# A change to a kernel

A Trainium2 kernel in raw Bass. Each change is traced through the code before it is run; then its result is given, and at the end why.

## The inputs

From the reference program:

~~~python
kernel_name = 'mk_seq_postln_d2_jaxref_r8_d3d2a6'
~~~

The reference program's inputs, by name, type and shape:

~~~text
L0_attn_x: float32 [2, 512, 512]
L0_attn_w_qkv: float32 [512, 768]
L0_attn_w_o: float32 [512, 512]
L0_ffn_bases: int8 [4, 512, 512]
L0_ffn_alphas: float32 [4, 512, 1]
L1_attn_in_proj_w: float32 [18560, 512]
L1_attn_conv_w: float32 [10240, 1, 4]
L1_attn_conv_b: float32 [10240]
L1_attn_dt_bias: float32 [128]
L1_attn_A_log: float32 [128]
L1_attn_D: float32 [128]
L1_attn_norm_w: float32 [8192]
L1_attn_out_w: float32 [512, 8192]
L1_ffn_base_W: float32 [512, 512]
L1_ffn_gate_W: float32 [28, 512]
L1_ffn_lora_A: float32 [28, 8, 512]
L1_ffn_lora_B: float32 [28, 512, 8]
~~~

## The kernel

This version passes the check below. Parts that the changes do not touch are left out, as marked.

~~~python
from contextlib import ExitStack
import numpy as np
import concourse.bass as bass
from concourse import mybir
F32 = mybir.dt.float32
F32R = mybir.dt.float32r
BF16 = mybir.dt.bfloat16
I8 = mybir.dt.int8
U32 = mybir.dt.uint32
ALU = mybir.AluOpType
ACT = mybir.ActivationFunctionType
AX_X = mybir.AxisListType.X
P = 128
SEQS, SEQ, DIM = 2, 512, 512
CHUNKS = SEQS * SEQ // P
CPS = SEQ // P
KT = DIM // P
EPS = 1e-5
HEADS, KV_HEADS, HD = 32, 8, 16
REP = HEADS // KV_HEADS
GROUP_COLS = (REP + 2) * HD
SCALE = HD ** -0.5
MASKED = -1e30
QUANT = 4
SSM_HEADS, HEAD_P, STATE, GROUPS, TAPS = 128, 64, 128, 8, 4
INNER = SSM_HEADS * HEAD_P
UNIT_HEADS = SSM_HEADS // GROUPS // 2
UNIT = UNIT_HEADS * HEAD_P
UT = UNIT // P
GROUP_W = INNER // GROUPS
STEPS = 2 * CHUNKS
SMALL = UT * (TAPS + 1) + UT
EXPERTS, RANK = 28, 8
LORA = EXPERTS * RANK
LORA_SCALE = 16 / RANK
SIDE = EXPERTS + LORA
class Named:
    def __init__(self, nc, ctx):
        self.nc, self.ctx = nc, ctx
    def sb(self, name, shape, dt=F32):
        return self.ctx.enter_context(self.nc.sbuf_tensor(name, shape, dt))
    def ps(self, name, shape, dt=F32):
        return self.ctx.enter_context(self.nc.psum_tensor(name, shape, dt))
    def sem(self, name):
        return self.ctx.enter_context(self.nc.semaphore(name))
def wait(eng, sem, value):
    if not (isinstance(value, int) and value <= 0):
        eng.wait_ge(sem, value)
def over(ap, n):
    p, a = ap.shape
    return ap.unsqueeze(2).to_broadcast([p, a, n])
def attention(nc, d, keep):
# ... lines 53 to 61 stand in the diff
        alphas = n.sb("alphas", [P, QUANT, DIM])
        wtmp = n.sb("wtmp", [P, DIM])
        ident_b = n.sb("ident_b", [P, P], BF16)
        mask_b = n.sb("mask_b", [P, P], BF16)
        prod = n.sb("rope_prod", [P, 4, CPS, REP + 1, HD // 2])
# ... lines 67 to 107 stand in the diff
                for b in range(SEQS):
                    sp.dma_start(xT[:, :, b * SEQ:(b + 1) * SEQ],
                                 d["xT"].rearrange("(k p) t -> p k t", p=P)[:, :, b * SEQ:(b + 1) * SEQ]).then_inc(in_x[b], 16)
                    if b == 0:
                        sp.dma_start(wqkv[:], d["wqkv"].rearrange("(k p) n -> p k n", p=P)).then_inc(in_w, 16)
                sp.dma_start(cos[:], d["cos"]).then_inc(in_tab, 16)
                sp.dma_start(sin[:], d["sin"]).then_inc(in_tab, 16)
                sp.dma_start(bases[:], d["bases"].rearrange("(k p) q o -> p k q o", p=P)).then_inc(in_q, 16)
                sp.dma_start(alphas[:].rearrange("p q o -> p (q o)"),
                             d["alphas"].to_broadcast([P, QUANT * DIM])).then_inc(in_q, 16)
            @block.tensor
            def _(pe):
                pe.wait_ge(in_w, 16)
                width = KV_HEADS * GROUP_COLS
                for c in range(CHUNKS):
                    if c % CPS == 0:
                        pe.wait_ge(in_x[c // CPS], 16)
                    if c >= 2:
# ... lines 126 to 226 stand in the diff
                done = 0
                for k in range(KT):
                    for q in range(QUANT):
                        dst = wq_t[:, k] if q == 0 else wtmp[:]
                        if done:
                            dve.wait_ge(weight, done)
                        dve.tensor_tensor(dst, alphas[:, q], bases[:, k, q], ALU.mult).then_inc(weight, 1)
                        done += 1
                        if q:
# ... lines 236 to 282 stand in the diff
                pool.memset(mask_b[:], 0.0).then_inc(consts, 1)
                pool.memset(one[:], 1.0).then_inc(consts, 1)
                pool.wait_ge(consts, 3)
                pool.affine_select(out=ident[:], in_=ident[:], compare_op=ALU.not_equal, fill=1.0, base=0,
# ... lines 287 to 334 stand in the diff
        attn, ident, wq_t, acc, xT = keep["attn"], keep["ident"], keep["wq_t"], keep["acc"], keep["xT"]
        cumT, dtT, lastB = keep["cumT"], keep["dtT"], keep["lastB"]
        x0 = n.sb("x0", [P, CHUNKS, DIM])
        wo = n.sb("w_o", [P, KT, DIM])
        x1 = n.sb("x1", [P, CHUNKS, DIM])
        aT = n.sb("srcT", [P, 2, KT, P])
        stats = n.sb("ln_stats", [P, 2, nc.vector.BN_STATS_DIM])
        mv = n.sb("ln_mv", [P, 2 * CHUNKS, 2])
        ve = n.sb("ln_ve", [P, 2 * CHUNKS])
        rstd = n.sb("ln_rstd", [P, 2 * CHUNKS])
        neg_half = n.sb("neg_half", [P, 1])
        w_dt = n.sb("w_dt", [P, KT, SSM_HEADS])
        head_small = n.sb("head_small", [P, 4])
        dt = n.sb("dt", [P, SEQS * SEQ])
        dabs = n.sb("dt_abs", [P, SEQS * SEQ])
        cum = n.sb("cum", [P, SEQS * SEQ])
        ones = n.sb("ones", [P, P])
        pT = n.ps("pT2", [P, 2, 512])
        pM = n.ps("pM2", [P, 2, 512])
        pD = n.ps("pD2", [P, 2, 512])
        in_x0, in_wo, in_dt, in_head = n.sem("in_x0"), n.sem("in_wo"), n.sem("in_dt"), n.sem("in_head")
        const2 = n.sem("const2")
        flipped, flip_out, mm_done, sum_done = n.sem("flipped"), n.sem("flip_out"), n.sem("mm_done"), n.sem("sum_done")
        stats_done, var_done, rstd_done, norm_done = n.sem("stats_done"), n.sem("var_done"), n.sem("rstd_done"), n.sem("norm2_done")
        dt_done, soft, scan = n.sem("dt_done"), n.sem("softplus_steps"), n.sem("decay_steps")
        th_done, th_out, to_dram, last_in = n.sem("th_done"), n.sem("th_out"), n.sem("to_dram"), n.sem("last_in")
        def source(stage, c, k):
            if stage == 0:
                b, cc = divmod(c, CPS)
                kv = b * KV_HEADS + 2 * k
                return attn[:, cc, kv:kv + 2, :].rearrange("p h n -> p (h n)")
            return (x1 if stage == 1 else acc)[:, c, k * P:(k + 1) * P]
        with nc.Block() as block:
            @block.sync
            def _(sp):
# ... lines 370 to 382 left out
                sp.dma_start(lastB[:].rearrange("p c h -> p (c h)"),
                             keep["last_dram"].rearrange("a c h -> a (c h)").to_broadcast([P, CHUNKS * SSM_HEADS])
# ... lines 385 to 387 left out
            def _(pe):
                fills = 0
                def flip(stage, c):
                    nonlocal fills
                    if stage:
                        pe.wait_ge(norm_done, (stage - 1) * CHUNKS + c + 1)
                    wait(pe, flip_out, fills - 1)
                    for k in range(KT):
                        last = pe.transpose(pT[:, fills % 2, k * P:(k + 1) * P], source(stage, c, k), ident[:])
                    last.then_inc(flipped, 1)
                    fills += 1
                def product(stage, c):
                    i = stage * CHUNKS + c
                    pe.wait_ge(flip_out, i + 1)
                    wait(pe, sum_done, i - 1)
                    w = wo if stage == 0 else wq_t
                    for k in range(KT):
                        last = pe.matmul(pM[:, i % 2], aT[:, i % 2, k], w[:, k], start=k == 0, stop=k == KT - 1)
                    last.then_inc(mm_done, 1)
# ... lines 407 to 417 left out
                for b in range(SEQS):
                    for k in range(KT):
                        last = pe.matmul(pD[:, b], w_dt[:, k], xT[:, k, b * SEQ:(b + 1) * SEQ],
                                         start=k == 0, stop=k == KT - 1)
                    last.then_inc(dt_done, 1)
                pe.wait_ge(scan, CHUNKS + 1)
                for i in range(2 * CHUNKS):
# ... lines 425 to 429 left out
                    src = (dt if i < CHUNKS else cum)[:, c * P:(c + 1) * P]
                    pe.transpose(pT[:, i % 2, 0:P], src, ident[:]).then_inc(th_done, 1)
            @block.scalar
            def _(act):
                for i in range(3 * CHUNKS):
                    act.wait_ge(flipped, i + 1)
                    src = pT[:, i % 2].rearrange("p (k t) -> p k t", k=KT)
                    if i < 2 * CHUNKS:
                        wait(act, mm_done, i - 1)
                        dst = aT[:, i % 2]
                    else:
                        c = i - 2 * CHUNKS
                        dst = xT[:, :, c * P:(c + 1) * P]
                    act.activation(dst, src, ACT.Copy).then_inc(flip_out, 1)
                act.wait_ge(in_head, 16)
                act.wait_ge(dt_done, SEQS)
                both = pD[:].rearrange("p b t -> p (b t)")
                act.activation(dt[:], both, ACT.Identity, bias=head_small[:, 0:1]).then_inc(soft, 1)
# ... lines 448 to 450 left out
                act.activation(dabs[:], dabs[:], ACT.Exp, scale=-1.0).then_inc(soft, 1)
                act.wait_ge(soft, 3)
                act.activation(dabs[:], dabs[:], ACT.Ln, bias=1.0).then_inc(soft, 1)
                act.activation(head_small[:, 2:3], head_small[:, 1:2], ACT.Exp).then_inc(soft, 1)
                for i in range(2 * CHUNKS):
                    act.wait_ge(th_done, i + 1)
                    act.activation((dtT if i < CHUNKS else cumT)[:, i % CHUNKS], pT[:, i % 2, 0:P],
                                   ACT.Copy).then_inc(th_out, 1)
            @block.vector
            def _(dve):
# ... lines 461 to 463 left out
                def residual(i):
                    stage, c = divmod(i, CHUNKS)
                    dst, res = (x1, x0) if stage == 0 else (acc, x1)
                    dve.wait_ge(mm_done, i + 1)
                    wait(dve, norm_done, i - CHUNKS + 1)
                    dve.tensor_tensor(dst[:, c], pM[:, i % 2], res[:, c], ALU.add).then_inc(sum_done, 1)
                    dve.wait_ge(sum_done, i + 1)
                    dve.bn_stats(stats[:, i % 2], dst[:, c]).then_inc(stats_done, 1)
# ... lines 472 to 474 left out
                    dve.tensor_scalar(ve[:, i:i + 1], mv[:, i, 1:2], EPS, None, ALU.add).then_inc(var_done, 1)
                def norm(i):
                    stage, c = divmod(i, CHUNKS)
                    dst = x1 if stage == 0 else acc
                    dve.wait_ge(rstd_done, i + 1)
                    dve.tensor_scalar(dst[:, c], dst[:, c], mv[:, i, 0:1], rstd[:, i:i + 1],
                                      ALU.subtract, ALU.mult).then_inc(norm_done, 1)
# ... lines 482 to 489 left out
                dve.scalar_tensor_tensor(dt[:], dt[:], 0.0, dabs[:], ALU.max, ALU.add).then_inc(scan, 1)
                dve.wait_ge(scan, 1)
                dve.tensor_scalar(dabs[:], dt[:], head_small[:, 2:3], -1.0, ALU.mult, ALU.mult).then_inc(stats_done, 1)
                dve.wait_ge(stats_done, 4 * CHUNKS + 1)
                dve.wait_ge(const2, 2)
                for c in range(CHUNKS):
                    cols = slice(c * P, (c + 1) * P)
                    dve.tensor_tensor_scan(cum[:, cols], ones[:], dabs[:, cols], 0.0, ALU.mult, ALU.add).then_inc(scan, 1)
# ... lines 498 to 503 left out
class Plan:
# ... lines 505 to 518 left out
    def events(self, g, k, last):
        fill = len(self.first) + self.fills * g + sum(len(e) for e in self.steps[:k])
        conv = len(self.first) + self.convs * g + sum(e[0] != "cb" for ev in self.steps[:k] for e in ev)
        out = []
        for e in self.steps[k]:
            if not (last and k >= CHUNKS + CPS):
                out.append((e, fill, conv))
            fill = fill + 1
            conv = conv + (e[0] != "cb")
        return out
    def emptied(self, g, k, i, sems):
        flat = [(kk, x) for kk, ev in enumerate(self.steps) for x in ev]
        p = sum(len(e) for e in self.steps[:k]) + i - 2
        if p < 0 and isinstance(g, int) and g == 0:
# ... lines 533 to 539 left out
    def parity(self, k, i):
        assert self.fills % 2 == 0
        return (len(self.first) + sum(len(e) for e in self.steps[:k]) + i) % 2
    def conv_parity(self, k, e):
        assert self.convs % 2 == 0
        at = [x for ev in self.steps[:k] for x in ev if x[0] != "cb"]
        return (len(self.first) + len(at) + [x for x in self.steps[k] if x[0] != "cb"].index(e)) % 2
    def ready(self, g, k, event):
        if isinstance(g, int) and g == 0 and k < 0:
            return self.first.index(event) + 1
# ... lines 550 to 552 left out
        flat = [(kk, x) for kk, ev in enumerate(self.steps) for x in ev if x[0] != "cb"]
        return count + flat.index((k, event)) + 1
PLAN = Plan()
def mixer(nc, d, keep):
    with ExitStack() as ctx:
        n = Named(nc, ctx)
        ident, acc, xT, cumT, dtT, lastB = (keep[k] for k in ("ident", "acc", "xT", "cumT", "dtT", "lastB"))
# ... lines 560 to 566 left out
        X = n.sb("x_channels", [P, UT, SEQS * SEQ])
        BC = n.sb("bc_channels", [P, 2, SEQS * SEQ])
# ... lines 569 to 574 left out
        exps = n.sb("group_exps", [P, 3, CHUNKS, 2 * UNIT_HEADS])
# ... lines 576 to 579 left out
        conv = n.sb("conv", [P, 2, SEQ])
# ... lines 581 to 594 left out
        both = n.sb("both_out", [P, DIM])
        p_gate, p_mix = n.ps("p_gate", [P, 512]), n.ps("p_mix", [P, 2, 512])
        p_out, p_intra, p_inter = n.ps("p_out", [P, 512]), n.ps("p_intra", [P, 512]), n.ps("p_inter", [P, 512])
        p_state, p_flip = n.ps("p_state", [P, 512]), n.ps("p_flip", [P, 512])
# ... lines 599 to 605 left out
        arg_done, exp_done, decay_done = n.sem("arg_done"), n.sem("decay_exp_done"), n.sem("decay_done")
# ... lines 607 to 622 left out
        PER_HALF = SEQS * (CPS - 1)
# ... lines 624 to 629 left out
        def flip_index(g, k, back):
            s = step(g, k)
            if back:
                return 2 * s + (1 if isinstance(s, int) and s == GROUPS * STEPS - 1 else 2)
            return 0 if isinstance(s, int) and s == 0 else 2 * s - 1
        def groups(eng, body):
            body(0, True, False)
            with eng.Fori(1, GROUPS - 1) as g:
                body(g, False, False)
            body(GROUPS - 1, False, True)
        def at(ap, g, ahead=0):
            i = g + ahead
            sub = ap[i:i + 1] if isinstance(i, int) else ap[bass.ds(i, 1)]
            return sub if len(sub.shape) == 2 else sub.rearrange("a p n -> (a p) n")
        with nc.Block() as block:
            @block.sync
            def _(sp):
                def gate_out(g, ahead, half):
                    sp.dma_start(wg[:, half].rearrange("p k n -> p (k n)"),
                                 at(d["w_gate"][:, half], g, ahead)).then_inc(in_gate[half], 16)
                    sp.dma_start(wo[:, half].rearrange("p k n -> p (k n)"),
                                 at(d["w_out"][:, half], g, ahead)).then_inc(in_out[half], 16)
                def channels(g, ahead, half):
                    sp.dma_start(wx[:, half].rearrange("p j k n -> p (j k n)"),
                                 at(d["w_x"][:, half], g, ahead)).then_inc(in_x[half], 16)
                    sp.dma_start(small[:, half], at(d["unit_small"][:, half], g, ahead)).then_inc(in_x[half], 16)
                def b_and_c(g, ahead):
                    sp.dma_start(wbc[:].rearrange("p j k n -> p (j k n)"), at(d["w_bc"], g, ahead)).then_inc(in_bc, 16)
                    sp.dma_start(small_bc[:].rearrange("p j n -> p (j n)"), at(d["bc_small"], g, ahead)).then_inc(in_bc, 16)
# ... lines 659 to 665 left out
                sp.dma_start(dB[:], d["skip"].to_broadcast([P, SSM_HEADS])).then_inc(in_skip, 16)
# ... lines 667 to 670 left out
                def group(g, first, last):
                    for k in range(STEPS):
                        half, c = divmod(k, CHUNKS)
                        s = step(g, k)
                        if c == 1:
                            wait(sp, out_done, s - 1)
# ... lines 677 to 691 left out
            def _(pe):
                freed = {"taps": taps, "cb": cb_done}
                def project(event, bank, half):
                    kind, j, b = event
                    w = wx[:, half, j] if kind == "x" else wbc[:, j]
                    for k in range(KT):
                        last = pe.matmul(p_mix[:, bank], w[:, k], xT[:, k, b * SEQ:(b + 1) * SEQ],
                                         start=k == 0, stop=k == KT - 1)
                    last.then_inc(mix_done, 1)
                pe.wait_ge(in_x[0], 32)
                for i, e in enumerate(PLAN.first):
                    if i == len(PLAN.first) - 3:
                        pe.wait_ge(in_bc, 32)
                    wait(pe, taps, (TAPS - 1) * (i - 1))
                    project(e, i % 2, 0)
                def flip_y(g, k):
# ... lines 708 to 710 left out
                    for j in range(UT):
                        last = pe.transpose(p_flip[:, j * P:(j + 1) * P], y[:, k % 2, j * P:(j + 1) * P], ident[:])
                    last.then_inc(flip_done, 1)
                def project_out(g, k):
# ... lines 715 to 718 left out
                    wait(pe, out_free, s)
                    for j in range(UT):
                        last = pe.matmul(p_out[:], yT[:, k % 2, j], wo[:, half, j], start=j == 0, stop=j == UT - 1)
                    last.then_inc(out_done, 1)
                def group(g, first, last):
                    for k in range(STEPS):
# ... lines 725 to 733 left out
                        wait(pe, flip_out, fi)
# ... lines 735 to 737 left out
                        if half == 0:
                            e, fill, _ = events[0]
                            bank = PLAN.parity(k, 0)
# ... lines 741 to 787 left out
            def _(act):
                def taps_of(event, half):
                    kind, j, _ = event
# ... lines 791 to 793 left out
                def last_tap(event, fill, index, bank, par, half):
# ... lines 795 to 797 left out
                    act.activation(conv[:, par], p_mix[:, bank], ACT.Identity, bias=w[:, TAPS:TAPS + 1],
                                   scale=w[:, TAPS - 1:TAPS]).then_inc(tap_first, 1)
                def activate(event, index, par):
                    kind, j, b = event
                    cols = slice(b * SEQ, (b + 1) * SEQ)
                    dst = X[:, j, cols] if kind == "x" else BC[:, j, cols]
# ... lines 804 to 812 left out
                def empty_y(g, k):
# ... lines 814 to 818 left out
                    act.activation(squares[:], y[:, k % 2], ACT.Square,
                                   accum_out=ssq[:, k // CHUNKS, k % CHUNKS:k % CHUNKS + 1]).then_inc(sq_done, 1)
# ... lines 821 to 858 left out
            def _(dve):
                dve.memset(neg_half[:], -0.5).then_inc(const3, 1)
                def run_taps(event, index, bank, par, half):
                    kind, j, _ = event
# ... lines 863 to 901 left out
                def group(g, first, last):
                    wait(dve, decay_done, step(g, 0))
                    wait(dve, xskip_done, step(g, 0))
                    if isinstance(g, int):
                        heads = slice(g * 2 * UNIT_HEADS, (g + 1) * 2 * UNIT_HEADS)
                    else:
                        heads = bass.ds(g * (2 * UNIT_HEADS), 2 * UNIT_HEADS)
# ... lines 909 to 1020 left out
        ident, x3 = keep["ident"], keep["acc"]
# ... lines 1022 to 1029 left out
        xT = n.sb("x3T", [P, 2, KT, P])
        side = n.sb("side", [P, 2, SIDE])
        top = n.sb("top8", [P, 2, 8])
# ... lines 1033 to 1038 left out
        pT = n.ps("pT4", [P, 2, 512])
        pB = n.ps("pB4", [P, 2, 512])
        pS = n.ps("pS4", [P, 2, 512])
# ... lines 1042 to 1109 left out
                def empty(c):
                    act.wait_ge(flipped, c + 1)
                    wait(act, base_done, c - 1)
                    act.activation(xT[:, c % 2], pT[:, c % 2].rearrange("p (k t) -> p k t", k=KT), ACT.Copy).then_inc(flip_out, 1)
                    act.wait_ge(side_done, c + 1)
                    wait(act, h_done, c - 1)
                    act.activation(side[:, c % 2], pS[:, c % 2, 0:SIDE], ACT.Copy).then_inc(side_out, 1)
                    act.wait_ge(pick_steps, PICK * c + 4)
                    act.activation(pick[:, c % 2, 3:4], pick[:, c % 2, 2:3], ACT.Exp).then_inc(gap_exp, 1)
# ... lines 1119 to 1190 left out
            "ident": n.sb("ident", [P, P]),
# ... lines 1192 to 1195 left out
            "xT": n.sb("xT", [P, KT, SEQS * SEQ]),
# ... lines 1197 to 1202 left out
            keep["attn"] = n0.sb("attn", [P, CPS, SEQS * KV_HEADS, REP * HD])
# ... lines 1204 to 1259 left out
~~~

## The check

Each version is built for the chip and then run in the instruction-level simulator with its race detector on. The run must end, and the outputs must be finite and agree with the reference within bounds. A version can fail by a data race, a semaphore race, a deadlock, NaN or inf, wrong values, a read of memory that it has not written, or a refusal by the build. The simulator fills memory that was never written with NaN and refuses most reads of bytes that still belong to an earlier tile.

## Change 1, to the kernel above

~~~diff
--- before.py
+++ after.py
@@ -53,9 +53,12 @@
     with ExitStack() as ctx:
         n = Named(nc, ctx)
         attn, ident, wq_t = keep["attn"], keep["ident"], keep["wq_t"]
+        ITS = SEQS * KV_HEADS
+        ROWS = 4 * HD
+        MAX_AT = 3 * HD
         xT = n.sb("xT0", [P, KT, SEQS * SEQ])
         wqkv = n.sb("wqkv", [P, KT, KV_HEADS * GROUP_COLS])
-        qkv = n.sb("qkv", [P, SEQS * KV_HEADS, CPS, GROUP_COLS])
+        qkv = n.sb("qkv", [P, ITS, CPS, GROUP_COLS])
         cos = n.sb("cos", [P, CPS, HD // 2])
         sin = n.sb("sin", [P, CPS, HD // 2])
         bases = n.sb("bases", [P, KT, QUANT, DIM], I8)
@@ -67,41 +70,66 @@
         one = n.sb("one", [P, 2, HD])
         q_rot = n.sb("q_rot", [P, CPS, REP, HD])
         k_rot = n.sb("k_rot", [P, CPS, HD])
-        qs = n.sb("q_split", [P, 2, CPS, REP, 2, 2, HD], F32R)
-        ks = n.sb("k_split", [P, 2, CPS, 4, 2, HD], F32R)
-        vs = n.sb("v_static", [P, 2, CPS, HD])
-        qT = n.sb("qT", [P, 2, REP // 2, SEQ], F32R)
+        qs = n.sb("q_split", [P, 2, CPS, REP, ROWS], F32R)
+        ks = n.sb("k_split", [P, 2, CPS, 2, ROWS], F32R)
+        vs = n.sb("v_one", [P, 2, CPS, HD + 1])
+        qT = n.sb("qT", [P, REP // 2, SEQ], F32R)
+        qmT = n.sb("qmT", [P, REP // 2, SEQ], F32R)
         kT = n.sb("kT", [P, 2, SEQ], F32R)
-        probs = n.sb("probs", [P, REP, SEQ])
-        probsT = n.sb("probsT", [P, 2, SEQ])
-        top = n.sb("row_max", [P, 2 * CPS, REP])
-        ntop = n.sb("neg_max", [P, 2 * CPS, REP])
-        total = n.sb("row_sum", [P, 2 * CPS, REP])
-        inv = n.sb("inv_sum", [P, 2 * CPS, REP])
-        pS = n.ps("pS", [P, REP, 512])
-        pT = n.ps("pT", [P, 2, 512])
-        pO = n.ps("pO", [P, 2, 512])
+        WIDE = P * CPS * (CPS + 1) // 2
+        probsT = n.sb("probsT", [P, 2, WIDE])
+        top = n.sb("row_max", [P, CPS, REP])
+        inv = n.sb("inv_sum", [P, CPS * REP])
+        pF = n.ps("pF", [P, 4, 512])
+        pK = n.ps("pK", [P, 3, 512])
+        pO = n.ps("pO", [P, 512])
         in_x = [n.sem(f"in_x{b}") for b in range(SEQS)]
         in_w, in_tab, in_q = n.sem("in_w"), n.sem("in_tab"), n.sem("in_q")
         consts, weight = n.sem("consts"), n.sem("weight_steps")
         proj_done, proj_out = n.sem("proj_done"), n.sem("proj_out")
         rope = n.sem("rope_steps")
-        s_done, max_done, nmax_done, exp_done = n.sem("s_done"), n.sem("max_done"), n.sem("nmax_done"), n.sem("exp_done")
-        t_done, t_act, t_dve = n.sem("t_done"), n.sem("t_evac_act"), n.sem("t_evac_dve")
-        pv_done, inv_done, norm_done = n.sem("pv_done"), n.sem("inv_done"), n.sem("norm_done")
-        ROPE = 13
-        FILLS = 3 + CPS * REP
-        PAIR = 2
-        def evac_of(fill):
-            if fill < 3:
-                return "dve", fill + 1
-            unit = fill - 3
-            return ("act", unit // 2 + 1) if unit % 2 == 0 else ("dve", 3 + unit // 2 + 1)
-        def wait_evac(eng, it, fill):
-            if fill < 0:
-                it, fill = it - 1, fill + FILLS
-            who, nth = evac_of(fill)
-            wait(eng, t_act if who == "act" else t_dve, it * (8 if who == "act" else 11) + nth)
+        f_done, f_act, f_dve = n.sem("fill_done"), n.sem("fill_out_act"), n.sem("fill_out_dve")
+        max_high, max_done = n.sem("max_high"), n.sem("max_done")
+        k_done, exp_done, pv_done = n.sem("key_scores"), n.sem("exp_done"), n.sem("pv_done")
+        inv_done, norm_done = n.sem("inv_done"), n.sem("norm_done")
+        ROPE = 14
+        UNITS = [(qc, tuple(range(r, r + n_))) for qc, n_ in ((0, 4), (1, 2), (2, 1), (3, 1)) for r in range(0, REP, n_)]
+        AHEAD = [("q", 0), ("q", 1), ("k", 0)] + [("max", u) for u in range(len(UNITS))]
+        BODY = [("q", 0), ("qm", 0), ("q", 1), ("qm", 1), ("k", 0)] + AHEAD[3:]
+        HEADS_K = REP * 3
+        assert len(BODY) % 4 == 0 and HEADS_K % 3 == 0
+        def bank(what):
+            return (len(AHEAD) + BODY.index(what)) % 4
+        def filled(it, what):
+            if isinstance(it, int) and it < 0:
+                return AHEAD.index(what) + 1
+            if isinstance(it, int) and it == ITS - 1:
+                return len(AHEAD) + len(BODY) * it + what[1] + 1
+            return len(AHEAD) + len(BODY) * it + BODY.index(what) + 1
+        def out_of(it, what):
+            if what[0] == "qm":
+                return f_act, it * 2 + what[1] + 1
+            return f_dve, (it + 1) * len(AHEAD) + AHEAD.index(what) + 1
+        def claimed(it, what):
+            p = BODY.index(what) - 4
+            if p < 0:
+                it, p = it - 1, p + len(BODY)
+                if isinstance(it, int) and it < 0:
+                    return out_of(-1, AHEAD[p - (len(BODY) - len(AHEAD))])
+            return out_of(it, BODY[p])
+        def bodies(eng, body):
+            for par in range(2):
+                body(par, par)
+            with eng.Fori(1, ITS // 2 - 1) as pair:
+                for par in range(2):
+                    body(pair * 2 + par, par)
+            for par in range(2):
+                body(ITS - 2 + par, par)
+        def more(it):
+            return not (isinstance(it, int) and it == ITS - 1)
+        def k_units(r):
+            return [[(0, 0)], [(1, 0), (3, 3 * P)], [(2, 0)]]
+        BLOCK_AT = {0: 0, 1: 512, 3: 512 + 3 * P, 2: 1024}
         with nc.Block() as block:
             @block.sync
             def _(sp):
@@ -126,101 +154,122 @@
                         pe.wait_ge(proj_out, c - 1)
                     for lo, hi in ((0, 512), (512, width)):
                         for k in range(KT):
-                            last = pe.matmul(pS[:, 2 * (c % 2) + lo // 512, 0:hi - lo], xT[:, k, c * P:(c + 1) * P],
+                            last = pe.matmul(pF[:, 2 * (c % 2) + lo // 512, 0:hi - lo], xT[:, k, c * P:(c + 1) * P],
                                              wqkv[:, k, lo:hi], start=k == 0, stop=k == KT - 1)
                     last.then_inc(proj_done, 1)
                 pe.wait_ge(proj_out, CHUNKS)
-                pe.wait_ge(consts, 6)
-                def pair_of_heads(pair):
-                    for par in range(PAIR):
-                        it = pair * PAIR + par
-                        def fill(i):
-                            wait_evac(pe, it, i - 2)
-                            return pT[:, (par * FILLS + i) % 2]
-                        def scores(qc, r):
-                            half = slice(64 * (r % 2), 64 * (r % 2) + 64)
-                            if r == 0 and qc == 0:
-                                wait_evac(pe, it, 2)
-                            if qc:
-                                pe.wait_ge(exp_done, it * CPS * REP + (qc - 1) * REP + r + 1)
-                            pe.matmul(pS[:, r, 0:(qc + 1) * P], qT[half, par, r // 2, qc * P:(qc + 1) * P],
-                                      kT[half, par, 0:(qc + 1) * P], start=True, stop=False)
-                            pe.matmul(pS[:, r, qc * P:(qc + 1) * P], ident_b[:], mask_b[:],
-                                      start=False, stop=True).then_inc(s_done, 1)
-                        def flip_probs(qc, r):
-                            pe.wait_ge(exp_done, it * CPS * REP + qc * REP + r + 1)
-                            bank = fill(3 + qc * REP + r)
-                            for j in range(qc + 1):
-                                last = pe.transpose(bank[:, j * P:(j + 1) * P], probs[:, r, j * P:(j + 1) * P], ident[:])
-                            last.then_inc(t_done, 1)
-                        def values(qc, r):
-                            wait_evac(pe, it, 3 + qc * REP + r)
-                            if r == 0:
-                                wait(pe, norm_done, it * CPS + qc - 1)
-                            for j in range(qc + 1):
-                                last = pe.matmul(pO[:, qc % 2, r * HD:(r + 1) * HD],
-                                                 probsT[:, (qc * REP + r) % 2, j * P:(j + 1) * P],
-                                                 vs[:, par, j, :], start=j == 0, stop=j == qc)
-                            last.then_inc(pv_done, 1)
-                        pe.wait_ge(rope, it * ROPE + ROPE)
-                        for j in range(REP // 2):
-                            bank = fill(j)
-                            for c in range(CPS):
-                                src = qs[:, par, c, 2 * j:2 * j + 2].rearrange("p h s u e -> p (h s u e)")
-                                last = pe.transpose(bank[:, c * P:(c + 1) * P], src.bitcast(F32), ident[:])
-                            last.then_inc(t_done, 1)
-                        bank = fill(2)
-                        for c in range(CPS):
-                            src = ks[:, par, c].rearrange("p u s e -> p (u s e)")
-                            last = pe.transpose(bank[:, c * P:(c + 1) * P], src.bitcast(F32), ident[:])
-                        last.then_inc(t_done, 1)
-                        for r in range(REP):
-                            scores(0, r)
-                        for qc in range(CPS):
-                            for r in range(REP):
-                                flip_probs(qc, r)
-                                if qc + 1 < CPS:
-                                    scores(qc + 1, r)
-                                if r:
-                                    values(qc, r - 1)
-                            values(qc, REP - 1)
-                pair_of_heads(0)
-                with pe.Fori(1, SEQS * KV_HEADS // PAIR) as pair:
-                    pair_of_heads(pair)
+                pe.wait_ge(consts, 10)
+                def flip_q(b, par, j):
+                    for c in range(CPS):
+                        src = qs[:, par, c, 2 * j:2 * j + 2].rearrange("p h n -> p (h n)")
+                        last = pe.transpose(pF[:, b, c * P:(c + 1) * P], src.bitcast(F32), ident[:])
+                    last.then_inc(f_done, 1)
+                def flip_k(b, par):
+                    for c in range(CPS):
+                        src = ks[:, par, c].rearrange("p u n -> p (u n)")
+                        last = pe.transpose(pF[:, b, c * P:(c + 1) * P], src.bitcast(F32), ident[:])
+                    last.then_inc(f_done, 1)
+                def for_maxima(b, par, u):
+                    qc, heads = UNITS[u]
+                    wide = (qc + 1) * P
+                    for i, r in enumerate(heads):
+                        rows = slice(ROWS * (r % 2), ROWS * (r % 2) + ROWS)
+                        pe.matmul(pF[:, b, i * wide:(i + 1) * wide], qT[rows, r // 2, qc * P:(qc + 1) * P],
+                                  kT[rows, par, 0:wide], start=True, stop=False)
+                        last = pe.matmul(pF[:, b, (i + 1) * wide - P:(i + 1) * wide], ident_b[:], mask_b[:],
+                                         start=False, stop=True)
+                    last.then_inc(f_done, 1)
+                def key_scores(it, par, r):
+                    rows = slice(ROWS * (r % 2), ROWS * (r % 2) + ROWS)
+                    if r % 2 == 0:
+                        pe.wait_ge(*out_of(it, ("qm", r // 2)))
+                    for u, unit in enumerate(k_units(r)):
+                        wait(pe, exp_done, it * HEADS_K + r * 3 + u - 2)
+                        for j, at in unit:
+                            wide = (CPS - j) * P
+                            pe.matmul(pK[:, u, at:at + wide], kT[rows, par, j * P:(j + 1) * P],
+                                      qmT[rows, r // 2, j * P:], start=True, stop=False)
+                            last = pe.matmul(pK[:, u, at:at + P], mask_b[:], ident_b[:], start=False, stop=True)
+                        last.then_inc(k_done, 1)
+                def values(it, par, r):
+                    pe.wait_ge(exp_done, it * HEADS_K + r * 3 + 3)
+                    if r == 0:
+                        wait(pe, norm_done, it)
+                    for qc in range(CPS):
+                        dst = pO[:, (qc * REP + r) * (HD + 1):(qc * REP + r + 1) * (HD + 1)]
+                        for j in range(qc + 1):
+                            at = BLOCK_AT[j] + (qc - j) * P
+                            last = pe.matmul(dst, probsT[:, r % 2, at:at + P], vs[:, par, j], start=j == 0, stop=j == qc)
+                    last.then_inc(pv_done, 1)
+                pe.wait_ge(rope, ROPE)
+                for i, (what, j) in enumerate(AHEAD):
+                    if i == 3:
+                        pe.wait_ge(*out_of(-1, ("k", 0)))
+                    elif i > 3:
+                        pe.wait_ge(*out_of(-1, AHEAD[i - 4]))
+                    if what == "q":
+                        flip_q(i % 4, 0, j)
+                    elif what == "k":
+                        flip_k(i % 4, 0)
+                    else:
+                        for_maxima(i % 4, 0, j)
+                def body(it, par):
+                    ahead = more(it)
+                    def claim(what):
+                        pe.wait_ge(*claimed(it, what))
+                        return bank(what)
+                    def maxima(lo, hi):
+                        for u in range(lo, hi):
+                            for_maxima(claim(("max", u)), 1 - par, u)
+                    if ahead:
+                        pe.wait_ge(rope, (it + 2) * ROPE)
+                        flip_q(claim(("q", 0)), 1 - par, 0)
+                    pe.wait_ge(max_done, it + 1)
+                    flip_q(claim(("qm", 0)), par, 0)
+                    if ahead:
+                        flip_q(claim(("q", 1)), 1 - par, 1)
+                    flip_q(claim(("qm", 1)), par, 1)
+                    key_scores(it, par, 0)
+                    if ahead:
+                        flip_k(claim(("k", 0)), 1 - par)
+                    key_scores(it, par, 1)
+                    values(it, par, 0)
+                    if ahead:
+                        pe.wait_ge(*out_of(it, ("k", 0)))
+                        maxima(0, 4)
+                    key_scores(it, par, 2)
+                    values(it, par, 1)
+                    if ahead:
+                        maxima(4, 8)
+                    key_scores(it, par, 3)
+                    values(it, par, 2)
+                    if ahead:
+                        maxima(8, len(UNITS))
+                    values(it, par, 3)
+                bodies(pe, body)
             @block.scalar
             def _(act):
                 for c in range(CHUNKS):
                     act.wait_ge(proj_done, c + 1)
-                    src = pS[:, 2 * (c % 2):2 * (c % 2) + 2].rearrange("p a n -> p (a n)")[:, 0:KV_HEADS * GROUP_COLS]
+                    src = pF[:, 2 * (c % 2):2 * (c % 2) + 2].rearrange("p a n -> p (a n)")[:, 0:KV_HEADS * GROUP_COLS]
                     act.activation(qkv[:, c // CPS * KV_HEADS:(c // CPS + 1) * KV_HEADS, c % CPS],
                                    src.rearrange("p (g n) -> p g n", g=KV_HEADS), ACT.Copy).then_inc(proj_out, 1)
-                def pair_of_heads(pair):
-                    for par in range(PAIR):
-                        it = pair * PAIR + par
-                        def exps(qc, r):
-                            act.wait_ge(nmax_done, it * CPS + qc + 1)
-                            wait(act, t_done, it * FILLS + 3 + (qc - 1) * REP + r + 1 if qc
-                                 else (it - 1) * FILLS + 3 + (CPS - 1) * REP + r + 1)
-                            act.activation(probs[:, r, 0:(qc + 1) * P], pS[:, r, 0:(qc + 1) * P], ACT.Exp,
-                                           bias=ntop[:, par * CPS + qc, r:r + 1], scale=SCALE,
-                                           accum_out=total[:, par * CPS + qc, r:r + 1]).then_inc(exp_done, 1)
-                        def empty(qc, r):
-                            if r % 2:
-                                return
-                            f = 3 + qc * REP + r
-                            act.wait_ge(t_done, it * FILLS + f + 1)
-                            wait(act, pv_done, it * CPS * REP + qc * REP + r - 1)
-                            act.activation(probsT[:, (qc * REP + r) % 2, 0:(qc + 1) * P],
-                                           pT[:, (par * FILLS + f) % 2, 0:(qc + 1) * P], ACT.Copy).then_inc(t_act, 1)
-                        for qc in range(CPS):
-                            for r in range(REP):
-                                exps(qc, r)
-                                if r:
-                                    empty(qc, r - 1)
-                            empty(qc, REP - 1)
-                pair_of_heads(0)
-                with act.Fori(1, SEQS * KV_HEADS // PAIR) as pair:
-                    pair_of_heads(pair)
+                def body(it, par):
+                    def rows_of_maxima(j):
+                        act.wait_ge(f_done, filled(it, ("qm", j)))
+                        act.activation(qmT[:, j], pF[:, bank(("qm", j))], ACT.Copy).then_inc(f_act, 1)
+                    def exps(r):
+                        wait(act, pv_done, it * REP + r - 1)
+                        for u, unit in enumerate(k_units(r)):
+                            act.wait_ge(k_done, it * HEADS_K + r * 3 + u + 1)
+                            wide = 2 * P if u == 2 else 4 * P
+                            act.activation(probsT[:, r % 2, u * 512:u * 512 + wide], pK[:, u, 0:wide], ACT.Exp,
+                                           scale=SCALE).then_inc(exp_done, 1)
+                    rows_of_maxima(0)
+                    rows_of_maxima(1)
+                    for r in range(REP):
+                        exps(r)
+                bodies(act, body)
             @block.vector
             def _(dve):
                 dve.wait_ge(in_q, 32)
@@ -236,47 +285,52 @@
                             dve.wait_ge(weight, done)
                             dve.tensor_tensor(wq_t[:, k], wq_t[:, k], wtmp[:], ALU.add).then_inc(weight, 1)
                             done += 1
-                def pair_of_heads(pair):
-                    for par in range(PAIR):
-                        it = pair * PAIR + par
-                        for i in range(3):
-                            dve.wait_ge(t_done, it * FILLS + i + 1)
-                            dst = qT[:, par, i] if i < 2 else kT[:, par]
-                            dve.tensor_copy(dst, pT[:, (par * FILLS + i) % 2].bitcast(F32)).then_inc(t_dve, 1)
-                        def empty(qc, r):
-                            if r % 2 == 0:
-                                return
-                            f = 3 + qc * REP + r
-                            dve.wait_ge(t_done, it * FILLS + f + 1)
-                            wait(dve, pv_done, it * CPS * REP + qc * REP + r - 1)
-                            dve.tensor_copy(probsT[:, (qc * REP + r) % 2, 0:(qc + 1) * P],
-                                            pT[:, (par * FILLS + f) % 2, 0:(qc + 1) * P]).then_inc(t_dve, 1)
-                        def maxima(qc):
-                            at = par * CPS + qc
-                            dve.wait_ge(s_done, it * CPS * REP + (qc + 1) * REP)
-                            dve.tensor_reduce(top[:, at], pS[:, :, 0:(qc + 1) * P], AX_X, ALU.max).then_inc(max_done, 1)
-                            dve.wait_ge(max_done, it * CPS + qc + 1)
-                            dve.tensor_scalar(ntop[:, at], top[:, at], -SCALE, None, ALU.mult).then_inc(nmax_done, 1)
-                        def normalise(qc):
-                            at = par * CPS + qc
-                            dve.wait_ge(exp_done, it * CPS * REP + (qc + 1) * REP)
-                            dve.reciprocal(inv[:, at], total[:, at]).then_inc(inv_done, 1)
-                            dve.wait_ge(inv_done, it * CPS + qc + 1)
-                            dve.wait_ge(pv_done, it * CPS * REP + (qc + 1) * REP)
-                            out = attn[:, qc, bass.ds(it, 1), :].rearrange("p a n -> p (a n)")
-                            dve.tensor_tensor(out.rearrange("p (r e) -> p r e", r=REP),
-                                              pO[:, qc % 2, 0:REP * HD].rearrange("p (r e) -> p r e", r=REP),
-                                              over(inv[:, at], HD), ALU.mult).then_inc(norm_done, 1)
-                        maxima(0)
-                        for qc in range(CPS):
-                            for r in range(REP):
-                                empty(qc, r)
-                            if qc + 1 < CPS:
-                                maxima(qc + 1)
-                            normalise(qc)
-                pair_of_heads(0)
-                with dve.Fori(1, SEQS * KV_HEADS // PAIR) as pair:
-                    pair_of_heads(pair)
+                def read_fill(it, what, b, par):
+                    dve.wait_ge(f_done, filled(it, what))
+                    kind, i = what
+                    if kind == "max":
+                        qc, heads = UNITS[i]
+                        src = pF[:, b, 0:len(heads) * (qc + 1) * P].rearrange("p (h t) -> p h t", h=len(heads))
+                        dve.tensor_reduce(top[:, qc, heads[0]:heads[-1] + 1], src, AX_X, ALU.max).then_inc(f_dve, 1)
+                    else:
+                        dve.tensor_copy(qT[:, i] if kind == "q" else kT[:, par], pF[:, b]).then_inc(f_dve, 1)
+                def rows(it, par):
+                    dve.wait_ge(*out_of(it, AHEAD[-1]))
+                    high, low = qs[:, par, :, :, MAX_AT], qs[:, par, :, :, MAX_AT + 1]
+                    dve.tensor_scalar(high, top[:], -1.0, None, ALU.mult).then_inc(max_high, 1)
+                    dve.wait_ge(max_high, it + 2)
+                    dve.scalar_tensor_tensor(low, top[:], -1.0, high.bitcast(F32), ALU.mult, ALU.subtract).then_inc(max_done, 1)
+                def normalise(it):
+                    dve.wait_ge(pv_done, (it + 1) * REP)
+                    o = pO[:, 0:CPS * REP * (HD + 1)].rearrange("p (a e) -> p a e", e=HD + 1)
+                    dve.reciprocal(inv[:], o[:, :, HD]).then_inc(inv_done, 1)
+                    dve.wait_ge(inv_done, it + 1)
+                    if isinstance(it, int):
+                        dst = attn[:, :, it, :]
+                    else:
+                        dst = attn[:, :, bass.ds(it, 1), :].rearrange("p c a n -> p c (a n)")
+                    dve.tensor_tensor(dst.rearrange("p c (r e) -> p c r e", r=REP),
+                                      o[:, :, 0:HD].rearrange("p (c r) e -> p c r e", r=REP),
+                                      inv[:].rearrange("p (c r) -> p c r", r=REP).unsqueeze(3).to_broadcast([P, CPS, REP, HD]),
+                                      ALU.mult).then_inc(norm_done, 1)
+                for i, what in enumerate(AHEAD):
+                    read_fill(-1, what, i % 4, 0)
+                rows(-1, 0)
+                def body(it, par):
+                    def take(what):
+                        read_fill(it, what, bank(what), 1 - par)
+                    if more(it):
+                        take(("q", 0))
+                        take(("q", 1))
+                    if not (isinstance(it, int) and it == 0):
+                        normalise(it - 1)
+                    if more(it):
+                        take(("k", 0))
+                        for u in range(len(UNITS)):
+                            take(("max", u))
+                        rows(it, 1 - par)
+                bodies(dve, body)
+                normalise(ITS - 1)
             @block.gpsimd
             def _(pool):
                 pool.memset(ident[:], 0.0).then_inc(consts, 1)
@@ -287,48 +341,55 @@
                                    pattern=[[-1, P]], channel_multiplier=1).then_inc(consts, 1)
                 pool.affine_select(out=mask_b[:], in_=mask_b[:], compare_op=ALU.is_ge, fill=MASKED, base=0,
                                    pattern=[[-1, P]], channel_multiplier=1).then_inc(consts, 1)
-                pool.wait_ge(consts, 5)
+                pool.memset(qs[:].rearrange("p a c h n -> p (a c h n)").bitcast(F32), 0.0).then_inc(consts, 1)
+                pool.memset(ks[:].rearrange("p a c u n -> p (a c u) n")[:, :, MAX_AT:].bitcast(F32), 0.0).then_inc(consts, 1)
+                pool.memset(vs[:].rearrange("p a c n -> p (a c) n")[:, :, HD:], 1.0).then_inc(consts, 1)
+                pool.wait_ge(consts, 8)
+                pool.memset(ks[:].rearrange("p a c u n -> p (a c u) n")[:, :, MAX_AT:MAX_AT + 2].bitcast(F32), 1.0).then_inc(consts, 1)
                 pool.tensor_copy(ident_b[:], ident[:]).then_inc(consts, 1)
-                def rotate(pair):
-                    for par in range(PAIR):
-                        it = pair * PAIR + par
+                def rotate(it, par):
+                    if isinstance(it, int):
+                        src = qkv[:, it]
+                    else:
                         src = qkv[:, bass.ds(it, 1)].rearrange("p a c n -> p (a c) n")
-                        heads = src[:, :, 0:(REP + 1) * HD].rearrange("p c (h i two) -> p c h i two", h=REP + 1, two=2)
-                        even, odd = heads[:, :, :, :, 0], heads[:, :, :, :, 1]
-                        shape = [P, CPS, REP + 1, HD // 2]
-                        co = cos[:].unsqueeze(2).to_broadcast(shape)
-                        si = sin[:].unsqueeze(2).to_broadcast(shape)
-                        base = it * ROPE
-                        wait(pool, rope, base)
-                        for n_, (a, t) in enumerate(((even, co), (odd, si), (even, si), (odd, co))):
-                            pool.tensor_tensor(prod[:, n_], a, t, ALU.mult).then_inc(rope, 1)
-                        pool.wait_ge(rope, base + 4)
-                        for at, (a, b, op) in enumerate(((0, 1, ALU.subtract), (2, 3, ALU.add))):
-                            q_out = q_rot[:].rearrange("p c h (i two) -> p c h i two", two=2)[:, :, :, :, at]
-                            k_out = k_rot[:].rearrange("p c (i two) -> p c i two", two=2)[:, :, :, at]
-                            pool.tensor_tensor(q_out, prod[:, a, :, 0:REP], prod[:, b, :, 0:REP], op).then_inc(rope, 1)
-                            pool.tensor_tensor(k_out, prod[:, a, :, REP], prod[:, b, :, REP], op).then_inc(rope, 1)
-                        pool.wait_ge(rope, base + 8)
-                        wait(pool, t_done, (it - 2) * FILLS + 3)
-                        wait(pool, pv_done, (it - 1) * CPS * REP)
-                        q_in = q_rot[:].rearrange("p c h e -> p (c h) e").unsqueeze(2).to_broadcast([P, CPS * REP, 2, HD])
-                        k_in = k_rot[:].unsqueeze(2).to_broadcast([P, CPS, 4, HD])
-                        q_parts = qs[:, par].rearrange("p c h s u e -> p (c h) s u e")
-                        q_high, q_low = q_parts[:, :, 0], q_parts[:, :, 1]
-                        k_high, k_low = ks[:, par, :, :, 0], ks[:, par, :, :, 1]
-                        pool.tensor_tensor(q_high, q_in, one[:].unsqueeze(1).to_broadcast([P, CPS * REP, 2, HD]),
-                                           ALU.mult).then_inc(rope, 1)
-                        pool.tensor_tensor(k_high, k_in, one[:, 0:1].unsqueeze(1).to_broadcast([P, CPS, 4, HD]),
-                                           ALU.mult).then_inc(rope, 1)
-                        pool.wait_ge(rope, base + 10)
-                        pool.tensor_tensor(q_low, q_in, q_high.bitcast(F32), ALU.subtract).then_inc(rope, 1)
-                        pool.tensor_tensor(k_low, k_in, k_high.bitcast(F32), ALU.subtract).then_inc(rope, 1)
-                        pool.tensor_copy(vs[:, par], src[:, :, (REP + 1) * HD:]).then_inc(rope, 1)
+                    heads = src[:, :, 0:(REP + 1) * HD].rearrange("p c (h i two) -> p c h i two", h=REP + 1, two=2)
+                    even, odd = heads[:, :, :, :, 0], heads[:, :, :, :, 1]
+                    shape = [P, CPS, REP + 1, HD // 2]
+                    co = cos[:].unsqueeze(2).to_broadcast(shape)
+                    si = sin[:].unsqueeze(2).to_broadcast(shape)
+                    base = it * ROPE
+                    wait(pool, rope, base)
+                    for n_, (a, t) in enumerate(((even, co), (odd, si), (even, si), (odd, co))):
+                        pool.tensor_tensor(prod[:, n_], a, t, ALU.mult).then_inc(rope, 1)
+                    pool.wait_ge(rope, base + 4)
+                    for at, (a, b, op) in enumerate(((0, 1, ALU.subtract), (2, 3, ALU.add))):
+                        q_out = q_rot[:].rearrange("p c h (i two) -> p c h i two", two=2)[:, :, :, :, at]
+                        k_out = k_rot[:].rearrange("p c (i two) -> p c i two", two=2)[:, :, :, at]
+                        pool.tensor_tensor(q_out, prod[:, a, :, 0:REP], prod[:, b, :, 0:REP], op).then_inc(rope, 1)
+                        pool.tensor_tensor(k_out, prod[:, a, :, REP], prod[:, b, :, REP], op).then_inc(rope, 1)
+                    pool.wait_ge(rope, base + 8)
+                    if not (isinstance(it, int) and it < 2):
+                        pool.wait_ge(f_done, filled(it - 2, ("qm", 1)))
+                        pool.wait_ge(pv_done, (it - 1) * REP)
+                    q_in = q_rot[:].rearrange("p c h e -> p (c h) e")
+                    q_parts = qs[:, par].rearrange("p c h n -> p (c h) n")
+                    k_parts = ks[:, par].rearrange("p c u n -> p c (u n)").rearrange("p c (a e) -> p c a e", e=HD)
+                    q_high, q_low = q_parts[:, :, 0:2 * HD].rearrange("p a (u e) -> p a u e", u=2), q_parts[:, :, 2 * HD:3 * HD]
+                    k_high, k_low = k_parts[:, :, 0:8:2], k_parts[:, :, 1:8:4]
+                    pool.tensor_tensor(q_high, q_in.unsqueeze(2).to_broadcast([P, CPS * REP, 2, HD]),
+                                       one[:].unsqueeze(1).to_broadcast([P, CPS * REP, 2, HD]), ALU.mult).then_inc(rope, 1)
+                    pool.tensor_tensor(k_high, k_rot[:].unsqueeze(2).to_broadcast([P, CPS, 4, HD]),
+                                       one[:, 0:1].unsqueeze(1).to_broadcast([P, CPS, 4, HD]), ALU.mult).then_inc(rope, 1)
+                    pool.memset(qs[:, par, :, :, MAX_AT:MAX_AT + 2].rearrange("p c h n -> p (c h) n").bitcast(F32),
+                                0.0).then_inc(rope, 1)
+                    pool.wait_ge(rope, base + 11)
+                    pool.tensor_tensor(q_low, q_in, q_high[:, :, 0].bitcast(F32), ALU.subtract).then_inc(rope, 1)
+                    pool.tensor_tensor(k_low, k_rot[:].unsqueeze(2).to_broadcast([P, CPS, 2, HD]),
+                                       k_high[:, :, 0:4:2].bitcast(F32), ALU.subtract).then_inc(rope, 1)
+                    pool.tensor_copy(vs[:, par, :, 0:HD], src[:, :, (REP + 1) * HD:]).then_inc(rope, 1)
                 pool.wait_ge(in_tab, 32)
                 pool.wait_ge(proj_out, CHUNKS)
-                rotate(0)
-                with pool.Fori(1, SEQS * KV_HEADS // PAIR) as pair:
-                    rotate(pair)
+                bodies(pool, rotate)
 def layer0_tail(nc, d, keep):
     with ExitStack() as ctx:
         n = Named(nc, ctx)
~~~

### Trace

1. Hunks in order.
- Hunk 1: constants `ITS`=16, `ROWS`=64, `MAX_AT`=48; `qkv` keeps its shape.
- Hunk 2: `qs`, `ks` reshaped to 64-column rows, `vs` gains a ones column, new `qmT`; PSUM becomes `pF` (4 banks), `pK` (3), `pO` (1); new semaphores; helpers `bank`, `filled`, `out_of`, `claimed`, `bodies`.
- Hunk 3: PE projects into `pF`, then runs a new pipeline; ACT copies `qmT` and runs the exps.
- Hunk 4: DVE `read_fill`, `rows`, `normalise`.
- Hunk 5: Pool gains constant memsets, a new split layout, and a 14th `rope` increment.

2. Counts. `UNITS` has 1+2+4+4 = 11 entries, `AHEAD` 14, `BODY` 16. PSUM is 4+3+1 = 8 banks. `pO` uses 16×17 = 272 columns. `rotate` increments `rope` 4+4+3+3 = 14 times, matching `ROPE`. For `consts`: the `ident` memset, `mask_b` and `one` give 3, the selects 5, three memsets 8, then the ones memset and the `ident_b` copy 10. That matches `pe.wait_ge(consts, 10)`.

3. Bank claims. `bank(("q",0))` = 14 % 4 = 2, continuing the prologue, whose last fill i=13 used bank 1. At it=0, `claimed` gives p = -4+16 = 12 and `AHEAD[10]`, which sat in bank 10 % 4 = 2. At it=5, `("qm",0)` has p=-3, so `BODY[13]` of it=4, bank 27 % 4 = 3, the same as `("qm",0)`. At it=15 only the qm fills occur: `filled` gives 14+240+1 = 255 and 256. The bookkeeping agrees. In the prologue, i=3 waits `f_dve` ≥ 3, so `qT` and `kT` are copied before the first maxima.

4. `ks` layout. `k_parts` has 8 blocks of 16 columns; u=0 is blocks 0 to 3, u=1 blocks 4 to 7. `MAX_AT` lies at blocks 3 and 7. `k_high` = `0:8:2` writes 0, 2, 4, 6, and `k_low` = `1:8:4` writes 1, 5. Blocks 3 and 7 keep the setup values 1, 1, 0.... Against q blocks high, high, low, max this forms qh·kh + qh·kl + ql·kh − max. The layout is consistent.

5. Masks. In `key_scores`, `matmul(pK[:, u, at:at + P], mask_b, ident_b)` adds the transpose of `mask_b`, which suits the keys-by-queries orientation. In unit 1, j=3 uses `start=True` at column 384 of the bank holding j=1. The Trainium skill, "PSUM — Partial Sum Buffer", says this clears the bits and leaves the data. j=1's mask matmul was issued earlier, so its columns are final. `BLOCK_AT[3]` = 896 matches 512+384.

6. Does Pool overwrite `qs[:, par]` under a reader? `rotate(it)` waits `f_done` ≥ `filled(it-2, ("qm",1))`. That flip follows `pe.wait_ge(max_done, it + 1)`, which orders the DVE `rows` writes before the Pool zeroing. For rotate(1) there is no such wait, but `rows(0, 1)` follows fills that PE issued after `rope` ≥ 28. The `vs` overwrite waits `pv_done` ≥ (it−1)×4. These close.

7. Setup memsets against `rotate(0)`. The whole-`qs` memset is ordered by `pool.wait_ge(consts, 8)`. The ones memset on `ks` follows that wait and touches columns 48 to 49, which `rotate` never writes. `one` is covered by `consts` ≥ 3.

8. `qT` lost its parity axis. In body it, `take(("q",0))` rewrites `qT[:, 0]`. Its last readers are the maxima matmuls of body it−1. The copy waits for `f_done` of a later PE fill, and the Trainium skill, "TensorE: Matmul & The Clock Gate", states that matmuls complete in program order. The same holds for `qmT` against `key_scores(it-1, ·, 3)` and for `kT[:, 1-par]`. Readers: `maxima(0,4)` waits `out_of(it, ("k",0))`, a later DVE count than both q copies.

9. `probsT` and `pK`. `exps(r)` waits `pv_done` ≥ 4it+r−1, which is `values(r-2)`, the earlier reader of slot r % 2. The wait on `exp_done` of 12it+3r+u−2 is the exp of bank u one head earlier. `values` at r=0 waits `norm_done` ≥ it. Is there a cycle? DVE runs `normalise(it-1)` after the two q takes and before the k take. PE issues both q flips before `values(it, par, 0)`, so no cycle forms. `inv` is rewritten after `pv_done`, which follows `norm_done`.

10. `top` also lost its slot axis. `rows(it)` reads `top[:]` twice; the second read increments `max_done`. The next body's reduces wait on fills that PE issues after `pe.wait_ge(max_done, it + 1)`. With `rows(-1)` giving 1, body 0 waits for 1, so the chain holds.

11. `for_maxima` with several heads in one bank. For `UNITS[0]` = (0, (0,1,2,3)), `wide`=128, all four heads write `pF[:, b]`. `rows` is 0:64 for even r and 64:128 for odd r. So the K=64 score matmuls come from different row tiles into one bank, over all four quadrants. The old code gave each head its own bank, `pS[:, r]`. The sequence is: rows 0:64 to columns 0:128, mask matmul (K=128) to 0:128, rows 64:128 to columns 128:256, mask, and so on. No semaphore lies between them: only `last.then_inc(f_done, 1)` at the end. Units 1 and 2 (qc=1, heads (0,1) and (2,3)) repeat the pattern at 256 columns.

12. Is that a conflict? The Trainium skill, "PSUM — Partial Sum Buffer", states that different row tiles cannot access one bank at the same time and that software must synchronise them. It also says two TensorE writes from different row tiles of one tiling mode into one bank and quadrant raise the collision error. A full-array mask matmul sits between the two tiles in the queue, but that is not a wait, and no printed wait or drain synchronises the row 0:64 write with the row 64:128 write. This occurs at the prologue fill i=3, the first maxima.

13. Same question for the other banks. In `pK`, successive heads alternate row tiles on bank u, but `wait(pe, exp_done, ...)` passes through ACT reading the previous head's result, which orders them. Within unit 1 both j share r. Single-head maxima units go to successive banks, each claimed through `f_dve`. Only step 11 stays open.

14. Operands. `high` is an F32R destination written by DVE; `qmT` is an F32R destination written by ACT from PSUM. The Trainium skill does not say either is refused. `normalise` has one PSUM tensor input, and Pool touches no PSUM. The Pool memsets go through `.bitcast(F32)`. The SBUF total cannot be formed, since the `keep` allocations are left out; `probsT` is 10 KiB while `probs` is gone.

15. Weighing. Counts, banks, layout and buffer reuse all close on printed waits. The one finding is the unsynchronised pair of row tiles in one `pF` bank in `for_maxima`, met on every schedule at `AHEAD[3]`. The intervening K=128 mask matmul leaves real doubt whether the detector treats the pair as ordered. A build refusal over F32R producers is a lesser possibility. The forecast is a PSUM bank conflict reported as a data race.

Verdict before the run: it fails with a data race (chance of passing: 42 in 100).

### Result

The version failed with a data race.

~~~text
PsumBankConflict: PSUM bank conflict (core 0): PE WRITE(pF) and the earlier PE WRITE(pF) both use PSUM bank 3, partitions 0-31, and nothing orders them: the earlier instruction is PE instruction #77 and engine PE is only synchronized with PE instructions through #76. PSUM collision: two Tensor Engine matmuls from different row tiles (stationary operands at SBUF partitions 0 and 64, tiling mode 64x128) write the same PSUM bank quadrant (partitions 0-127 and 0-127) without ordering. The PE array runs different row tiles of one tiling mode concurrently; on trn2 this is NRT error 1004 (PSUM_COLLISION) at 4 or more fp32 columns per matmul and silently wrong sums at 1-2 columns.
Prior Instruction I-150 :  PE Matmult wait:S[fill_out_dve]>=3 out=[dt.float32@pF_set+1536:[[2048, 128], [1, 128]]] in=[dt.float32r@kT_set:[[1024, 64], [1, 128]], dt.float32r@qT_set:[[1024, 64], [1, 128]]] start_tensor_calc=True stop_tensor_calc=False tile_size=(64, 128) tile_position=(0, 0) 
Current Instruction I-152 :  PE Matmult out=[dt.float32@pF_set+1664:[[2048, 128], [1, 128]]] in=[dt.float32r@kT_set+65536:[[1024, 64], [1, 128]], dt.float32r@qT_set+65536:[[1024, 64], [1, 128]]] start_tensor_calc=True stop_tensor_calc=False tile_size=(64, 128) tile_position=(64, 0) 
~~~

## Trying a fix

Steps 11 and 12 found this fault. #77 (I-150) is head 0's score matmul at tile (0, 0), behind `fill_out_dve` >= 3; I-152 is head 1's at (64, 0), both in `pF` bank 3. Each later head of a `for_maxima` unit needs a wait on its predecessor's mask matmul, which keeps `UNITS` and bank rotation.

~~~diff
--- before.py
+++ after.py
@@ -93,4 +93,5 @@
         k_done, exp_done, pv_done = n.sem("key_scores"), n.sem("exp_done"), n.sem("pv_done")
         inv_done, norm_done = n.sem("inv_done"), n.sem("norm_done")
+        row_turn = n.sem("row_turn")
         ROPE = 14
         UNITS = [(qc, tuple(range(r, r + n_))) for qc, n_ in ((0, 4), (1, 2), (2, 1), (3, 1)) for r in range(0, REP, n_)]
@@ -98,4 +99,5 @@
         BODY = [("q", 0), ("qm", 0), ("q", 1), ("qm", 1), ("k", 0)] + AHEAD[3:]
         HEADS_K = REP * 3
+        TURNS = sum(len(heads) - 1 for _, heads in UNITS)
         assert len(BODY) % 4 == 0 and HEADS_K % 3 == 0
         def bank(what):
@@ -170,8 +172,11 @@
                         last = pe.transpose(pF[:, b, c * P:(c + 1) * P], src.bitcast(F32), ident[:])
                     last.then_inc(f_done, 1)
-                def for_maxima(b, par, u):
+                def for_maxima(b, it, par, u):
                     qc, heads = UNITS[u]
                     wide = (qc + 1) * P
+                    turn = (it + 1) * TURNS + sum(len(e[1]) - 1 for e in UNITS[:u])
                     for i, r in enumerate(heads):
+                        if i:
+                            pe.wait_ge(row_turn, turn + i)
                         rows = slice(ROWS * (r % 2), ROWS * (r % 2) + ROWS)
                         pe.matmul(pF[:, b, i * wide:(i + 1) * wide], qT[rows, r // 2, qc * P:(qc + 1) * P],
@@ -179,4 +184,6 @@
                         last = pe.matmul(pF[:, b, (i + 1) * wide - P:(i + 1) * wide], ident_b[:], mask_b[:],
                                          start=False, stop=True)
+                        if i + 1 < len(heads):
+                            last.then_inc(row_turn, 1)
                     last.then_inc(f_done, 1)
                 def key_scores(it, par, r):
@@ -213,5 +220,5 @@
                         flip_k(i % 4, 0)
                     else:
-                        for_maxima(i % 4, 0, j)
+                        for_maxima(i % 4, -1, 0, j)
                 def body(it, par):
                     ahead = more(it)
@@ -221,5 +228,5 @@
                     def maxima(lo, hi):
                         for u in range(lo, hi):
-                            for_maxima(claim(("max", u)), 1 - par, u)
+                            for_maxima(claim(("max", u)), it, 1 - par, u)
                     if ahead:
                         pe.wait_ge(rope, (it + 2) * ROPE)
~~~

Each non-final head's mask matmul increments `row_turn`, and the next head waits for exactly that count. A full set of maxima has 3+1+1 = 5 turns, so bases 0, 5, 10 and onward match the prologue and the bodies. Every increment is waited on at once by PE, so no cycle or uncounted increment arises. `pK` is already separated by `exp_done`. The remaining risks are one more semaphore, the loop's extra register waits, and a race or numeric fault previously hidden. Chance of passing: 80 in 100.

The patched version passed the check.

The run confirms the cure in the simulator; the patched version was not run on a chip. Each `row_turn` wait passes only when the previous head's mask matmul, and with it the score matmul before it, has completed. It adds five waits per set of maxima, and keeps `UNITS` and the bank rotation. The qc=1 waits were not tested apart from the qc=0 ones. The printed code shows no further place to mend.

## Why change 1 failed

The deciding rule is in the Trainium skill, "PSUM — Partial Sum Buffer": different row tiles of one tiling mode must not write one bank and quadrant unsynchronised. Before the change each head had its own bank, `pS[:, r]`.

At 128 columns both sources give error 1004 on a chip when the writes overlap. Whether the mask matmul keeps them apart there is not run.

The trace in hindsight. The forecast before the first run was right, and steps 11 and 12 decided it. One phrase in step 14 is false: "The Pool memsets go through `.bitcast(F32)`". The `vs` memset has no bitcast; `vs` is already F32. Step 14 left the SBUF total open on left-out lines.

The results settle step 15's doubts for the check: the mask matmul does not count as ordering, and the build accepted the F32R destinations. The repeat named in step 11, heads (0,1) and (2,3) at qc=1, keeps its layout in the patched version and is ordered there by `row_turn`.

To carry over. When a change packs the outputs of several matmuls with K of 64 or less into one PSUM bank, list the start partition of each matmul's operands. Wherever it changes between matmuls of one tiling mode within one bank and quadrant, look for a wait on the earlier matmul's completion or an explicit drain; an unsynchronised full-array matmul in between did not count as ordering here.
